# A change to a kernel

A Trainium2 kernel in raw Bass. Each change is traced through the code before it is run; then its result is given, and at the end why.

## The inputs

The reference program's inputs, by name, type and shape:

~~~text
L0_attn_x: float32 [4, 512, 512]
L0_attn_qkv: float32 [512, 1536]
L0_attn_o_proj: float32 [512, 512]
L0_attn_gamma: float32 [512]
L0_attn_beta: float32 [512]
L0_ffn_W1: float32 [2048, 512]
L0_ffn_W2: float32 [512, 2048]
L0_ffn_W3: float32 [2048, 512]
L1_attn_B: float32 [256, 512]
L1_attn_C: float32 [512, 256]
L1_attn_D: float32 [512]
L1_ffn_gate_w: float32 [1408, 512]
L1_ffn_up_w: float32 [1408, 512]
L1_ffn_down_w: float32 [512, 1408]
L1_ffn_gate_s: float32 [1408]
L1_ffn_up_s: float32 [1408]
L1_ffn_down_s: float32 [512]
~~~

## The kernel

This version passes the check below. Parts that the changes do not touch are left out, as marked.

~~~python
from contextlib import ExitStack
import numpy as np
import concourse.bass as bass
import concourse.mybir as mybir
from concourse.alu_op_type import AluOpType as ALU
F32 = mybir.dt.float32
F32R = mybir.dt.float32r
I32 = mybir.dt.int32
MAX = bass.bass_isa.ReduceOp.max
ACT = mybir.ActivationFunctionType
AX = mybir.AxisListType
P = 128
D = 512
KD = D // P
CH = 4
TOK = 512
TT = TOK // P
PT = 2 * TT
# ... lines 19 to 24 left out
KIB = 1024
UNITS = {"A": HA // P, "B": HB // P}
# ... lines 27 to 30 left out
W13_BASE = {"A": 0, "B": UNITS["A"], "S": UNITS["A"] + UNITS["B"]}
W2_BASE = {"A": 0, "B": BLOCKS["A"], "S": BLOCKS["A"] + BLOCKS["B"]}
PASSES = [("A", 0, 0), ("A", 0, 1), ("A", 2, 0), ("A", 2, 1), ("B", 3, 0), ("B", 3, 1), ("B", 5, 0), ("B", 5, 1)]
BEFORE_T, BEFORE_B, BEFORE_S = 2, 4, 6
# ... lines 35 to 37 left out
BX, BY, BZ, BW, BV, RING = 0, 1, 2, 3, 4, 5
# ... lines 39 to 41 left out
TWICE_IN, TURNED_EARLY = (12, 13, 14, 15), (13, 14, 15)
# ... lines 43 to 45 left out
LATE = {4: {}, 5: {0: (5, 6, 7)}, 6: {0: (1, 2), 1: (3,)}, 7: {0: (5, 6, 7)}}
FINISH = {4: {}, 5: {1: (0, 1), 2: (2, 3), 3: (4,), 4: (5, 6, 7)}, 6: {}, 7: {1: (0, 1), 2: (2, 3), 3: (4, 5, 6, 7)}}
STATS = {4: {0: (0, 1), 1: (2, 3), 2: (4, 5), 3: (6, 7)}, 5: {3: (0, 1, 2, 3), 4: (4, 5), 5: (None, None, 6, 7)},
# ... lines 49 to 53 left out
SWAPPED = (0, 2, 3)
BLOCK = 32
LANDED = 16 * 4
FIRST_CONVERSION = {5: 6, 6: 5, 7: 6}
TURNS = {4: (4, 5, 6, 7), 5: (5, 6, 7, 8), 6: (4, 5, 6, 7), 7: ()}
AHEAD = (0, 1, 2)
class Pass:
    def __init__(self, no, kind, li, pair, u0, v0, w2_0):
        self.no, self.kind, self.li, self.pair = no, kind, li, pair
        self.u0, self.v0, self.n, self.w2_0 = u0, v0, UNITS[kind], w2_0
# ... lines 64 to 67 left out
        self.turn_slots = TURNS.get(no, tuple(range(self.offset + 4, self.offset + 4 + PT // 2)))
        self.downs = [[] for _ in range(self.n + 1)]
        self.turns = [[] for _ in range(self.n + 1)]
class Plan:
    def __init__(self):
        self.passes, self.bank, self.free_by, self.user = [], {}, {}, {}
        self.lo_no, self.hid_set, self.w2_slot_free, self.before = {}, {}, {}, {}
        self.u = self.w2 = self.d = self.lo = self.uses = 0
        self.own, self.other, self.spare = [], [], 2
        self.turn = self.norm = PT
        self.norm_base = {}
        for no in range(len(PASSES)):
# ... lines 80 to 87 left out
        self.bank[key] = b = RING + 3 - banks + self.uses % banks
# ... lines 89 to 91 left out
    def add_pass(self, no):
        kind, li, pair = PASSES[no]
        ps = Pass(no, kind, li, pair, self.u, self.u + (no >= BEFORE_S), self.w2)
        self.passes.append(ps)
        if no not in (BEFORE_T - 1, len(PASSES) - 1):
            self.norm_base[no] = self.norm
            self.norm += PT
        tiles = {s: [] for s in range(ps.n + 1)}
# ... lines 100 to 104 left out
        for s in range(ps.n + 1):
            for g, i in tiles[s]:
                self.before[self.d] = newest.get(i)
                newest[i] = self.d
                if s == ps.n and kind == "B" and i < len(END_BANKS):
                    self.bank["d", self.d] = END_BANKS[i]
                    self.user[END_BANKS[i]] = ("d", self.d)
                    ps.downs[s].append((g, i, self.d))
                    self.d += 1
                else:
                    self.down(ps.downs[s], g, i, 3)
# ... lines 116 to 128 stand in the diff
                    self.turn += 1
        if kind == "B":
# ... lines 131 to 164 left out
        for what, c, tiles in STATE_ORDER:
# ... lines 166 to 182 left out
def build(nc, t):
    plan = Plan()
    passes = plan.passes
    w2_raw = nc.dram_tensor("w2_scratch", [HA // P, P, D], F32).ap()
    w13_kept = nc.dram_tensor("w13_kept", [W13_BASE["S"] + 1, P, 2 * 7 * 2 * P], F32).ap()
# ... lines 188 to 193 stand in the diff
        def sem(name):
            return ctx.enter_context(nc.semaphore(name))
# ... lines 196 to 203 left out
        def at(name, shape, dt, region, offset=0):
            return nc.alloc_sbuf_tensor_at(name, shape, dt, offset=where[region] + offset)
# ... lines 206 to 208 left out
        xs = at("xs", [P, 5, 2, TOK], F32, "xs")
        w13 = at("w13", [P, 2, 2, 14 * P], F32R, "w13")
        w2 = at("w2", [P, 4, 2, D], F32R, "w2")
        hid = at("hid", [P, 5, 2, TOK], F32R, "hid")
        hid_more = [at(f"hid_more{i}", [P, 2, TOK], F32R, "xs", (8 + 4 * i) * KIB) for i in range(2)]
        sg = at("sg", [P, 3, TOK], F32, "sg")
        xn = at("xn", [P, 4, D], F32, "xn")
# ... lines 216 to 225 left out
        LAST_W2 = W2_BASE["S"] + 1
# ... lines 227 to 229 left out
        q_hi = at("q_hi", [P, KD, TOK], F32R, "xc", 32 * KIB)
        q_lo = at("q_lo", [P, KD, TOK], F32R, "xc", 40 * KIB)
        v_hi = at("v_hi", [P, KD, D], F32R, "w2")
        v_lo = at("v_lo", [P, KD, D], F32R, "w2", 8 * KIB)
# ... lines 234 to 239 stand in the diff
        att_hi = [at(f"att_hi{i}", [P, KD, D], F32R, *att_at[i]) for i in range(4)]
        att_lo = [at(f"att_lo{i}", [P, KD, D], F32R, att_at[i][0], att_at[i][1] + 8 * KIB) for i in range(4)]
        fw_hi = [at(f"fw_hi{i}", [P, 4, D], F32R, *((("xc", 32 * KIB), ("w2", 0))[i])) for i in range(2)]
        fw_lo = [at(f"fw_lo{i}", [P, 4, D], F32R, *((("xc", 40 * KIB), ("w2", 8 * KIB))[i])) for i in range(2)]
        fw_tmp = at("fw_tmp", [P, 4, D], F32, "sp", 8 * KIB)
# ... lines 245 to 263 left out
        gamma, beta = small[:, 0:KD], small[:, KD:2 * KD]
# ... lines 265 to 286 left out
        ps_ = ctx.enter_context(nc.psum_tensor("psum", [P, 8, D], F32))
        def bank(b):
            return ps_[:, b, :]
# ... lines 290 to 297 left out
        kept13 = [sem(f"kept13_{i}") for i in range(2)]
        kept2 = [sem(f"kept2_{i}") for i in range(4)]
# ... lines 300 to 320 left out
        y_seeded, z_seeded, w_seeded, p5_kept, c22_ready = (sem("y_seeded"), sem("z_seeded"), sem("w_seeded"),
                                                            sem("p5_kept"), sem("c22_ready"))
        c11_read, c12_read, c21_read, c22_read = sem("c11_read"), sem("c12_read"), sem("c21_read"), sem("c22_read")
# ... lines 324 to 328 left out
        stats_ready, rstd_ready, xn_ready = sem("stats_ready"), sem("rstd_ready"), sem("xn_ready")
        swapped = sem("swapped")
        s_swapped, s_stored, s_in = sem("s_swapped"), sem("s_stored"), sem("s_in")
        turn_ready, turned, sums_ready = sem("turn_ready"), sem("turned"), sem("sums_ready")
        xc_hi_ready, xc_ready = sem("xc_hi_ready"), sem("xc_ready")
        skip_done, term_added = sem("skip_done"), sem("term_added")
        sn_ready, sturn_ready, s_hi_ready, s_ready = (sem("sn_ready"), sem("sturn_ready"), sem("s_hi_ready"),
# ... lines 336 to 343 stand in the diff
        att_done, att_added = sem("att_done"), sem("att_added")
        dve_step, pool_step, table_in = sem("dve_step"), sem("pool_step"), sem("table_in")
        freed = {"d": added, "n": turned, "s": s_ready}
# ... lines 347 to 361 stand in the diff
        for ps in passes[BEFORE_B:]:
# ... lines 363 to 411 left out
        def raw(n, r):
# ... lines 413 to 417 left out
        def w13_source(n):
            part = flat[:, 4:11, :] if odd(n) else flat[:, 1:8, :] if n < W13_BASE["S"] else flat[:, 0:7, :]
# ... lines 420 to 438 left out
        def s_tile(c, i):
            return xn[:, i, :] if c == 2 else y[:, i, :]
        def next_tile(c, i):
            return xn[:, i, :] if c == 0 else y[:, TT + i, :]
        def t_tile(n):
            h, j = n // 2, n % 2
# ... lines 445 to 452 stand in the diff
            if zero != "b":
# ... lines 454 to 462 left out
        def _(sp):
            def w13_part(v, block, cols, landed):
                sp.dma_start(w13[:, v % 2, 0, cols].bitcast(F32), w13_kept[block][:, cols]).then_inc(landed[v % 2], 16)
            def w13_load(v, block, second_before=None, with_low=True, low_before=False):
                if v < 2 * UNITS["A"]:
                    sp.wait_ge(kept13[block % 2], nth(block, 2))
                if block == W13_BASE["B"]:
                    for i in range(2):
                        sp.wait_ge(kept13[i], nth(W13_BASE["S"] - i, 2))
# ... lines 472 to 505 left out
            def flat_load(n):
                first, second = ((t["w1a"][n], t["w3a"][n]) if n < W13_BASE["B"] else (t["b"][0], t["b"][1])
                                 if n == W13_BASE["S"] else (t["gate"][n - W13_BASE["B"]], t["up"][n - W13_BASE["B"]]))
                landed, _ = raw_landed(n)
# ... lines 510 to 571 left out
            def turn_load(ps, k):
                c, cols = k // 2, slice(k % 2 * 2 * P, (k % 2 + 1) * 2 * P)
                sp.wait_ge(swapped, swaps_before(ps) + 2 * k + 2)
                if k:
                    sp.wait_ge(turn_in[ps.no], k * LANDED)
                elif SWAPPED.index(ps.no):
                    sp.wait_ge(*all_turned(SWAPPED[SWAPPED.index(ps.no) - 1] + 1))
                for a in range(P // BLOCK):
                    sp.dma_start(turn_scratch[:, :, :, a, :].rearrange("i b k t -> i (b k) t"),
                                 swap[a * BLOCK:(a + 1) * BLOCK, :, :, :, :].rearrange("p b k j i -> p (b k) (j i)")
                                 ).then_inc(turn_stored[ps.no], 16)
                sp.wait_ge(turn_stored[ps.no], (k + 1) * LANDED)
# ... lines 584 to 589 stand in the diff
                    rows = slice(h * P // BLOCK, (h + 1) * P // BLOCK)
# ... lines 591 to 593 left out
                sp.wait_ge(t_full, filled["v", 2, 1])
# ... lines 595 to 651 left out
            for ps in passes[1:]:
                if ps.no == BEFORE_T:
                    sp.wait_ge(mix_split_kept, 16 * len(MIX_IN))
                    sp.wait_ge(p4_done, T_UNITS)
                    for m in range(2):
                        sp.dma_start(mix_hi[m][:, :, :].rearrange("p k d -> p (k d)").bitcast(F32),
# ... lines 658 to 663 stand in the diff
                    early, late_low = ps.kind == "B" and s < 4, ps.kind == "B" and s in AHEAD
                    if s + 1 < ps.n:
                        w13_load(ps.v0 + s + 1, W13_BASE[ps.kind] + s + 1,
                                 ps.u0 + s - 1 if ps.kind == "B" and s else None, not early,
# ... lines 668 to 681 left out
                    if ps.no in SWAPPED and s in ps.norms:
                        turn_load(ps, ps.norms.index(s))
                    if ps.no == 1:
                        if s == 0:
                            sp.dma_start(half_down_s[:, :], t["down_s"]).then_inc(hds_in, 16)
                        if 1 <= s <= UNITS["B"] + 1:
# ... lines 688 to 694 stand in the diff
            for c in range(2):
                sp.wait_ge(x_final, 2 * PT + (c + 1) * TT)
                sp.dma_start(t["out"][:, c * TT:(c + 1) * TT, :], x[:, c * TT:(c + 1) * TT, :]).then_inc(out_done, 16)
            for i in range(PT):
                by_pool = sum(k <= i for k in FINISHED_BY_POOL)
                if i in FINISHED_BY_POOL:
                    sp.wait_ge(x_ended, by_pool)
                else:
                    sp.wait_ge(x_final, 3 * PT + i + 1 - by_pool)
                sp.dma_start(t["out"][:, PT + i, :], x[:, PT + i, :]).then_inc(out_done, 16)
            sp.wait_ge(out_done, 16 * (2 + PT))
        @block.tensor
        def _(pe):
# ... lines 708 to 742 left out
            def turn(source, b):
                for k in range(KD):
                    last = pe.transpose(ps_[:, b, k * P:(k + 1) * P], source[:, k * P:(k + 1) * P], ident[:, :])
                return last
            def bank_free(kind, n):
                user = plan.free_by[kind, n]
                if user:
                    pe.wait_ge(freed[user[0]], user[1] + 1)
# ... lines 751 to 759 left out
            def rest_wait(ps, s):
                v = ps.v0 + s
                pe.wait_ge(w13_rest_in[v % 2], nth(v - passes[1].v0, 2))
            def weights_wait(ps, s, exact):
# ... lines 764 to 766 left out
                else:
                    pe.wait_ge(w13_in[v % 2], nth(v - passes[1].v0, 2))
                    if ps.kind == "A":
                        rest_wait(ps, s)
                    if not exact:
                        pe.wait_ge(w13_lo_in[v % 2], nth(v - passes[1].v0, 2))
# ... lines 773 to 780 stand in the diff
                    pe.wait_ge(tanh_ready, 2 * CH)
                if after_ternary(ps, s):
                    pe.wait_ge(added, ended_before(ps, END_BANKS.index(BX)))
                if u:
                    pe.wait_ge(c11_read, u)
# ... lines 786 to 788 left out
            def fifth_product(ps, s, exact):
                u = ps.u0 + s
                weights_wait(ps, s, exact)
                if u:
                    pe.wait_ge(p5_kept, u)
# ... lines 794 to 800 left out
                if after_ternary(ps, s):
                    pe.wait_ge(added, ended_before(ps, END_BANKS.index(BV)))
# ... lines 803 to 838 left out
            def group_wait(ps, g):
                for b in ps.groups[g]:
# ... lines 841 to 843 left out
                    else:
                        pe.wait_ge(w2_in[n % 4], nth(n - BLOCKS["A"], 4))
            def down(ps, g, i, d, exact):
                onto = ps.kind == "B" and g == len(ps.groups) - 1
                if onto:
                    pe.wait_ge(seeded, seeds_before(ps) + SEED_ORDER.index(i) + 1)
# ... lines 850 to 854 left out
            def fill(ps, tiles, exact):
                g = len(ps.groups) - 2
                group_wait(ps, g)
                for i in tiles:
                    pe.wait_ge(seeded, seeds_before(ps) + SEED_ORDER.index(i) + 1)
                    last = group(ps, g, i, plan.bank["d", ps.downs[-1][i][2]], False, False, exact,
                                 i == FILL_ORDER[0])
                if tiles[-1] == FILL_ORDER[-1]:
# ... lines 863 to 878 stand in the diff
                        if ps.kind == "B":
                            fill(ps, FILL_ORDER[:1], exact)
                        second_half(ps, s, exact)
                        turn_tiles(ps, s)
                    if ps.no == 0 and s == 2:
# ... lines 884 to 896 stand in the diff
                for g, i, d in ps.downs[ps.n]:
                    down(ps, g, i, d, exact)
            def state_up(c, j):
                b, v, m = 2 * (c % 2) + j, S_UNIT, s_blocks(c).start
                if c < 2:
                    pe.wait_ge(xc_ready, conv_base(BEFORE_S) - 4 + 2 * c + 2)
                    if j == 0:
                        pe.wait_ge(c11_read, S_UNIT)
# ... lines 905 to 908 left out
                        pe.wait_ge(added, ended_before(passes[BEFORE_S], END_BANKS.index(BZ if c else BY)))
# ... lines 910 to 912 left out
                if c == 0 and j == 0:
                    pe.wait_ge(w13_in[v % 2], nth(v - passes[1].v0, 2))
                    pe.wait_ge(w13_rest_in[v % 2], nth(v - passes[1].v0, 2))
                    pe.wait_ge(w13_lo_in[v % 2], nth(v - passes[1].v0, 2))
# ... lines 917 to 958 left out
            def pair_wait(key):
                w = t_use[key]
                if w >= 2:
                    pe.wait_ge(t_free, w - 1)
                return w % 2 * 2
# ... lines 964 to 992 left out
            def attend(c, i):
                if i % 2 == 0:
                    pe.wait_ge(t_free, t_use["v", c, i // 2] + 1)
                pe.wait_ge(p_ready, TT * c + i + 1)
                for k in range(i + 1):
                    ks = slice(k * P, (k + 1) * P)
                    h = p_at(c, i)
# ... lines 1000 to 1015 stand in the diff
                pe.wait_ge(mix_in[0], 32)
# ... lines 1017 to 1019 left out
                for c in range(CH):
                    v_pair(c, 0)
                    pe.wait_ge(t_free, t_use["q", c, 1] + 1)
                    if c == 0:
                        pe.wait_ge(p5_kept, T_UNITS)
# ... lines 1025 to 1034 left out
                            attend(c, i)
                        break
# ... lines 1037 to 1049 stand in the diff
            def start_turns(c):
                for i in range(TT):
                    n = TT * c + i
                    pe.wait_ge(xn_ready, n + 1)
# ... lines 1054 to 1057 left out
                    turn(xn[:, i, :], (BV if c else BX) + i).then_inc(turn_ready, 1)
# ... lines 1059 to 1090 left out
        def _(act):
            copy, AF = nc.scalar.activation, ACT
# ... lines 1093 to 1152 left out
            def w13_split(n):
# ... lines 1154 to 1161 left out
                else:
                    if n == W13_BASE["B"]:
                        act.wait_ge(xc_ready, 14)
                    else:
                        act.wait_ge(kept13[(n - 1) % 2], nth(n - 1, 2))
                    out = prep13[:, 0, :]
                copy(out, w13_source(n), AF.Copy).then_inc(w13_hi_ready, 1)
            def w2_split(n):
                act.wait_ge(w2raw_in[n % 2], nth(n, 2))
                if n < BLOCKS["A"]:
                    if n == 0:
                        act.wait_ge(fw_full, 16)
                    if n >= 4:
                        act.wait_ge(down_ready, plan.w2_slot_free[n] + 1)
                        act.wait_ge(kept2[n % 4], nth(n - 4, 4))
                    out = w2[:, n % 4, 0, :]
                else:
                    if n == LAST_W2:
                        act.wait_ge(w13_ready, W13_BASE["S"] + 1)
                    elif n > BLOCKS["A"]:
                        act.wait_ge(kept2[(n - 1) % 4], nth(n - 1, 4))
                    out = (prep2_last if n == LAST_W2 else prep2)[:, 0, :]
                copy(out, w2_in_raw[:, n % 2, :], AF.Copy).then_inc(w2_hi_ready, 1)
            def low_parts(k):
                act.wait_ge(w13_ready, W13_BASE["B"] + k + 1)
                act.wait_ge(w2_ready, W2_BASE["B"] + k + 1)
                parts = [prep13[:, 1, 0:7 * P], prep13[:, 1, 7 * P:], prep2[:, 1, :]]
                for i, part in enumerate(parts):
                    if k or i:
# ... lines 1191 to 1221 stand in the diff
            def seed_y(u):
                act.wait_ge(p1_done, u + 1)
# ... lines 1224 to 1227 left out
                copy(bank(BY), bank(BX), AF.Copy).then_inc(y_seeded, 1)
            def keep_p5(u, ps=None):
# ... lines 1230 to 1241 left out
                copy(own(u), bank(BV), AF.Copy).then_inc(p5_kept, 1)
# ... lines 1243 to 1280 left out
            def seed_w(u):
# ... lines 1282 to 1286 left out
                copy(bank(BW), bank(BY), AF.Copy).then_inc(w_seeded, 1)
            def silu_c12(ps, s):
# ... lines 1289 to 1292 left out
                if u == S_UNIT:
                    act.wait_ge(skip_done, 2 * PT)
                copy(other(u), bank(BZ), AF.Silu, scale=gate_scale(ps, s)).then_inc(c12_read, 1)
            def up_slot(ps, s):
# ... lines 1297 to 1308 left out
                if u == 0:
                    convert(ps, 5)
                    convert(ps, 6)
# ... lines 1312 to 1325 stand in the diff
                    if s > 1:
                        low_parts(s - 2)
# ... lines 1328 to 1335 stand in the diff
                    if ps.no == 0 and s == ps.norms[0]:
                        act.wait_ge(mix_split_kept, 32)
                    norm_pair(ps, ps.norms.index(s))
# ... lines 1339 to 1344 left out
                    fw_scale(3, 3)
                if ps.no == 1 and s == UNITS["B"] + 1:
# ... lines 1347 to 1373 stand in the diff
                    user, n = plan.free_by["d", d]
                    act.wait_ge(freed[user], n + 1)
                else:
                    reader = {BX: c11_read, BV: p5_kept, BZ: c12_read, BY: c22_ready, BW: c21_read}[plan.bank["d", d]]
                    act.wait_ge(reader, ps.u0 + ps.n)
                act.wait_ge(added, plan.before[d] + 1)
                copy(bank(plan.bank["d", d]), y[:, i, :], AF.Copy).then_inc(seeded, 1)
# ... lines 1381 to 1385 left out
            def ternary_slot(ps, s):
                u, last, ahead = ps.u0 + s, s == ps.n - 1, s in AHEAD
                if after_ternary(ps, s):
                    act.wait_ge(added, ended_before(ps, END_BANKS.index(BY)))
# ... lines 1390 to 1498 left out
            def pair_hi(key, dst):
                w = t_use[key]
                act.wait_ge(t_full, filled[key])
                for i in range(2):
                    copy(dst[:, 2 * key[2] + i, :], bank(w % 2 * 2 + i), AF.Copy).then_inc(att_hi_ready, 1)
            def numerators(c, i):
# ... lines 1505 to 1508 left out
                copy(sg[:, i % 2, 0:n], ps_[:, 4 + i, 0:n], AF.Exp, bias=negmax[:, i:i + 1], scale=SCORE_SCALE,
                     accum_out=rowsum[:, i:i + 1]).then_inc(exp_ready, 1)
            def p_hi(c, i):
                act.wait_ge(p_full, TT * c + i + 1)
                if i >= 2 and c + 1 < CH:
# ... lines 1514 to 1536 stand in the diff
                pair_hi(("q", 0, 1), q_hi)
                for c in range(CH):
# ... lines 1539 to 1554 left out
                    if not more:
                        convert(passes[BEFORE_T], 1)
                        convert(passes[BEFORE_T], 2)
# ... lines 1558 to 1571 stand in the diff
                    if more:
                        pair_hi(("q", c + 1, 1), q_hi)
                    if c == 2:
                        convert(passes[BEFORE_T], 0)
# ... lines 1576 to 1578 left out
            copy(low_max[:, 1:2], minus_half[:, 0:1], AF.Silu).then_inc(table_in, 1)
            act.wait_ge(had_in, 16)
            copy(had, had_raw[:, :], AF.Copy).then_inc(had_ready, 1)
            copy(neg_had, had_raw[:, :], AF.Copy, scale=-1.0).then_inc(had_ready, 1)
# ... lines 1583 to 1634 left out
        def _(pool):
# ... lines 1636 to 1724 left out
            for k in FINISHED_BY_POOL:
                _, i, d = passes[-1].downs[-1][k]
# ... lines 1727 to 1729 left out
        def _(dve):
            tt = nc.vector.tensor_tensor
# ... lines 1732 to 1737 left out
            def norm_stats(tiles=range(TT)):
                c = events[0] % CH
                if tiles[0] == 0 and events[0]:
                    dve.wait_ge(stats_ready, events[0])
                for i in tiles:
                    last = nc.vector.bn_stats(stats[:, i, :], x[:, c * TT + i, :])
                link(last)
                for i in tiles:
                    last = nc.vector.bn_aggr(meanvar[:, c * TT + i, :], stats[:, i, :])
                if tiles[-1] == TT - 1:
                    last.then_inc(stats_ready, 1)
                    events[0] += 1
# ... lines 1750 to 1889 left out
            def gated_second(ps, s):
                u, scale = ps.u0 + s, up_scale(ps, s)
# ... lines 1892 to 1895 left out
            def gated_first(ps, s):
                u, scale = ps.u0 + s, up_scale(ps, s)
                dve.wait_ge(c11_read, u + 1)
# ... lines 1899 to 1904 left out
            def second_stats(h):
                dve.wait_ge(fn_ready, 2 * h + 2)
                if h:
                    dve.wait_ge(stats2_ready, h)
                for j in range(2):
                    last = nc.vector.bn_stats(stats2[:, j, :], first_norm_tile(h, j))
                link(last)
                if h:
                    dve.wait_ge(rstd2_ready, h)
# ... lines 1914 to 1926 stand in the diff
                if u == 0:
# ... lines 1928 to 1933 left out
                elif ps.no == 0 and s + 1 < UNITS["A"]:
# ... lines 1935 to 1944 stand in the diff
                        convert(following, 1)
# ... lines 1946 to 1951 left out
                for k, (g, i, d) in enumerate(ps.downs[s]):
                    add_tile(ps, g, i, d)
                    if k == (TT - 1 if ps.no == 0 else 1):
# ... lines 1955 to 1963 stand in the diff
                    middle(ps, s, at)
# ... lines 1965 to 1975 left out
                if not last:
# ... lines 1977 to 1980 left out
                    if u == 1:
# ... lines 1982 to 1987 stand in the diff
                if ps.no == 0 and s != 1 and s + 2 < UNITS["A"]:
# ... lines 1989 to 2008 left out
            def tail(ps):
                following, m = follower(ps), 4
                tiles = ps.downs[ps.n]
# ... lines 2012 to 2017 left out
            def extra(ps, s, n):
                late, final, tiles = (table[ps.no].get(s, ()) for table in (LATE, FINISH, STATS))
# ... lines 2020 to 2100 left out
            def ternary_end(ps):
                tiles, m = ps.downs[-1], 2
# ... lines 2103 to 2130 left out
            def state_add(c, i):
                _, tile, d = plan.s_downs[c][i]
# ... lines 2133 to 2197 left out
            def pair_lo(key, dst_hi, dst_lo):
# ... lines 2199 to 2203 left out
                last.then_inc(t_free, 1)
# ... lines 2205 to 2212 left out
            def p_lo(c, i):
# ... lines 2214 to 2217 left out
                tt(hid[:, h, 1, 0:n], ps_[:, 4 + i, 0:n], hid[:, h, 0, 0:n], ALU.subtract).then_inc(p_ready, 1)
            def attended(c, i):
                link(nc.vector.reciprocal(rowinv[:, i:i + 1], rowsum[:, i:i + 1]))
                at_x = x[:, c * TT + i, :]
                dve.wait_ge(att_done, TT * c + i + 1)
# ... lines 2223 to 2237 stand in the diff
                    dve.wait_ge(xn_ready, 2 * PT + TT * c + i + 1)
# ... lines 2239 to 2246 stand in the diff
                pair_lo(("q", 0, 1), q_hi, q_lo)
                for c in range(CH):
# ... lines 2249 to 2251 left out
                        maxima(c, i)
                    p_lo(c, 0)
# ... lines 2254 to 2261 stand in the diff
                    pair_lo(("v", c, 1), v_hi, v_lo)
                    if not more:
# ... lines 2264 to 2270 left out
                        convert(passes[BEFORE_T], 5)
                        attended(c, 3)
                        break
# ... lines 2274 to 2287 stand in the diff
                    attended(c, 2)
                    pair_lo(("q", c + 1, 1), q_hi, q_lo)
# ... lines 2290 to 2390 left out
~~~

## The check

Each version is built for the chip and then run in the instruction-level simulator with its race detector on. The run must end, and the outputs must be finite and agree with the reference within bounds. A version can fail by a data race, a semaphore race, a deadlock, NaN or inf, wrong values, a read of memory that it has not written, or a refusal by the build. The simulator fills memory that was never written with NaN and refuses most reads of bytes that still belong to an earlier tile.

## Change 1, to the kernel above

~~~diff
--- before.py
+++ after.py
@@ -116,13 +116,7 @@
                 if i == PT - 1:
                     for b in ps.groups[g]:
                         self.w2_slot_free[self.w2 + b + 4] = self.d - 1
-            if no == BEFORE_T - 1:
-                if s in TURNED_EARLY:
-                    for j, b in enumerate((BV, BX)):
-                        n = 2 * TURNED_EARLY.index(s) + j
-                        self.bank["t", n] = b
-                        ps.turns[s].append((n, n))
-            elif no < len(PASSES) - 1 and no not in SWAPPED and s in ps.turn_slots:
+            if BEFORE_T <= no < len(PASSES) - 1 and no not in SWAPPED and s in ps.turn_slots:
                 for j in range(2):
                     self.use(("n", self.turn), 3)
                     ps.turns[s].append((self.turn, 2 * ps.turn_slots.index(s) + j))
@@ -188,6 +182,7 @@
     w2_kept = nc.dram_tensor("w2_kept", [W2_BASE["S"] + 2, P, 2 * D], F32).ap()
     turn_scratch = nc.dram_tensor("turn_scratch", [BLOCK, P // BLOCK, KD, P // BLOCK, 2 * BLOCK], F32).ap()
     s_scratch = nc.dram_tensor("s_scratch", [2, KD, 2 * P // BLOCK, BLOCK, P // BLOCK, 2 * BLOCK], F32).ap()
+    x_scratch = nc.dram_tensor("x_scratch", [2, KD, P // BLOCK, BLOCK, P // BLOCK, 2 * BLOCK], F32).ap()
     mix_raw = nc.dram_tensor("mix_raw", [2, P, KD * D], F32).ap()
     mix_kept = nc.dram_tensor("mix_kept", [2, P, 2, KD * D], F32).ap()
     with ExitStack() as ctx:
@@ -234,6 +229,8 @@
         xt_hi = [at(f"xt_hi{i}", [P, KD, TOK], F32R, r) for i, r in enumerate(("xs", "sp"))]
         xt_lo = [at(f"xt_lo{i}", [P, KD, TOK], F32R, r, 8 * KIB) for i, r in enumerate(("xs", "sp"))]
         xnb = at("xnb", [P, 4, D], F32, "hid", 8 * KIB)
+        xt_swap = [at(f"xt_swap{i}", [P, KD, P // BLOCK, BLOCK, 2], F32, "xn", 4 * i * KIB) for i in range(2)]
+        xt_raw = [at(f"xt_raw{i}", [P, KD, 2 * P], F32, *((("xs", 16 * KIB), ("hid", 16 * KIB))[i])) for i in range(2)]
         s_swap = at("s_swap", [P, 2, KD, P // BLOCK, BLOCK, 2], F32, "hid", 8 * KIB)
         att_raw = [at(f"att_raw{i}", [P, KD, D], F32, *((("xc", 48 * KIB), ("w13", 16 * KIB))[i])) for i in range(2)]
         att_at = [("xc", 0), ("xc", 16 * KIB), ("w13", 0), ("hid", 0)]
@@ -336,8 +333,9 @@
                                                       sem("s_ready"))
         fn_ready, stats2_ready, rstd2_ready = sem("fn_ready"), sem("stats2_ready"), sem("rstd2_ready")
         xnb_ready, y_added = sem("xnb_ready"), sem("y_added")
-        tt_ready, affine_ready, xt_hi_ready, xt_ready = (sem("tt_ready"), sem("affine_ready"), sem("xt_hi_ready"),
-                                                         sem("xt_ready"))
+        affine_ready, xt_hi_ready, xt_ready = sem("affine_ready"), sem("xt_hi_ready"), sem("xt_ready")
+        xt_swapped = sem("xt_swapped")
+        xt_stored, xt_in = [sem(f"xt_stored{i}") for i in range(2)], [sem(f"xt_in{i}") for i in range(2)]
         t_full, t_free, att_hi_ready = sem("t_full"), sem("t_free"), sem("att_hi_ready")
         score_ready, max_ready, exp_ready, p_full, p_ready = (sem("score_ready"), sem("max_ready"), sem("exp_ready"),
                                                               sem("p_full"), sem("p_ready"))
@@ -347,15 +345,11 @@
         T_UNITS = passes[BEFORE_T].u0
         T_DOWNS = plan.downs_before_t
         S_UNIT, S_W2 = plan.s_unit, plan.s_w2
-        t_use = {("x", 1, 1): 0, ("q", 0, 0): 1, ("q", 0, 1): 2}
+        t_use = {("q", 0, 0): 0, ("q", 0, 1): 1}
         for c in range(CH):
-            extra = {0: [("x", 2, 0), ("q", 1, 0), ("x", 2, 1), ("q", 1, 1)],
-                     1: [("x", 3, 0), ("q", 2, 0), ("x", 3, 1), ("q", 2, 1)],
-                     2: [("q", 3, 0), ("q", 3, 1)], 3: []}[c]
-            for key in [("v", c, 0), ("v", c, 1)] + extra:
+            for key in [("v", c, 0), ("v", c, 1)] + [("q", c + 1, j) for j in range(2) if c + 1 < CH]:
                 t_use[key] = len(t_use)
-        products = [key for key in t_use if key[0] in "qv"]
-        filled = {key: n + 1 for n, key in enumerate(products)}
+        filled = {key: n + 1 for n, key in enumerate(t_use)}
         def nth(n, slots):
             return 16 * (n // slots + 1)
         last_nth, landed = {}, [0, 0]
@@ -445,8 +439,20 @@
             return xn[:, 2 + j, :] if h < 4 else xnb[:, 2 * (h % 2) + j, :]
         def p_at(c, i):
             return i % 2 if c + 1 < CH else i
+        def first_norm_half(h):
+            return 0 if h < 4 else h % 2
         def first_norm_tile(h, j):
-            return xn[:, j, :] if h < 4 else xn[:, 2 * (h % 2) + j, :]
+            return xn[:, 2 * first_norm_half(h) + j, :]
+        def stored(h):
+            return xt_stored[h % 2], 16 * (h // 2 + 1)
+        def raw_half(h):
+            return h % 2 if h >= 4 else 0
+        def raw_loads(h):
+            return LANDED * sum(raw_half(i) == raw_half(h) for i in range(h + 1))
+        def xt_cols(tile, h):
+            return tile[h // 2 % 2][:, :, h % 2 * 2 * P:(h % 2 + 1) * 2 * P].rearrange("p k (i t) -> p k i t", i=2)
+        def raw_cols(h):
+            return xt_raw[raw_half(h)][:, :, :].rearrange("p k (t i) -> p k i t", i=2)
         block = ctx.enter_context(nc.Block())
         def three(pe, out, a_hi, a_lo, b_hi, b_lo, start, stop, zero=None, onto=False):
             pe.matmul(out, a_hi, b_hi, start=start, stop=False, skip_group_check=onto)
@@ -584,6 +590,24 @@
                 for b in range(P // BLOCK):
                     sp.dma_start(xs[b * BLOCK:(b + 1) * BLOCK, 2 * c:2 * c + 2, :, cols].rearrange("p h k t -> p (h k) t"),
                                  turn_scratch[:, b, :, :, :].rearrange("i k a t -> i k (a t)")).then_inc(turn_in[ps.no], 16)
+            def xt_store(h):
+                sp.wait_ge(xt_swapped, 2 * h + 2)
+                if h >= 2:
+                    sp.wait_ge(xt_in[raw_half(h - 2)], raw_loads(h - 2))
+                sp.dma_start(x_scratch[h % 2].rearrange("k a i b t -> (a i) k (b t)"),
+                             xt_swap[first_norm_half(h)][:, :, :, :, :].rearrange("p k b t j -> p k (b t j)")
+                             ).then_inc(xt_stored[h % 2], 16)
+            def xt_load(h):
+                if h:
+                    sp.wait_ge(xt_ready, 2 * (h if h <= 4 else h - 1))
+                else:
+                    sp.wait_ge(kept2[(LAST_W2 - 1) % 4], nth(LAST_W2 - 1, 4))
+                sp.wait_ge(*stored(h))
+                for b in range(P // BLOCK):
+                    sp.dma_start(xt_raw[raw_half(h)][b * BLOCK:(b + 1) * BLOCK, :, :].rearrange(
+                                     "p k (a t) -> p (k a) t", t=2 * BLOCK),
+                                 x_scratch[h % 2][:, :, :, b, :].rearrange("k a i t -> i (k a) t")
+                                 ).then_inc(xt_in[raw_half(h)], 16)
             def s_turn(c):
                 for h in range(2):
                     sp.wait_ge(s_swapped, TT * c + 2 * h + 2)
@@ -658,6 +682,11 @@
                                      mix_kept[m][:, 0, :]).then_inc(mix_in[m], 16)
                         sp.dma_start(mix_lo[m][:, :, :].rearrange("p k d -> p (k d)").bitcast(F32),
                                      mix_kept[m][:, 1, :]).then_inc(mix_in[m], 16)
+                    for h in (4, 6):
+                        for i in range(2):
+                            xt_store(h + i)
+                        for i in range(2):
+                            xt_load(h + i)
                     for c in range(2):
                         s_turn(c)
                 for s in range(ps.n):
@@ -688,7 +717,12 @@
                             w13_out(W13_BASE["B"] + s - 1)
                             w2_out(W2_BASE["B"] + s - 1)
                             if s == UNITS["B"] + 1:
+                                xt_store(0)
                                 w2_out(LAST_W2)
+                                xt_load(0)
+                        elif s in TWICE_IN:
+                            xt_store(TWICE_IN.index(s))
+                            xt_load(TWICE_IN.index(s))
                     if ps.no == BEFORE_S - 1 and s == 1:
                         sp.wait_ge(xc_ready, conv_base(ps.no) + 7)
                         sp.dma_start(skip_row[:, :], t["skip_d"]).then_inc(skip_in, 16)
@@ -773,8 +807,6 @@
             def first_product(ps, s, exact):
                 u = ps.u0 + s
                 weights_wait(ps, s, exact)
-                if ps.no == BEFORE_T - 1 and s - 1 in TURNED_EARLY:
-                    pe.wait_ge(xt_ready, 2 * TURNED_EARLY.index(s - 1) + 2)
                 if ps.no == BEFORE_T and s == 0:
                     pe.wait_ge(t_free, len(t_use))
                 if ps.no == BEFORE_S and s == 0:
@@ -863,16 +895,10 @@
                     last.then_inc(fill_done, 1)
             def turn_tiles(ps, s):
                 for n, tile in ps.turns[s]:
-                    if ps.no == BEFORE_T - 1:
-                        pe.wait_ge(p5_kept if plan.bank["t", n] == BV else c11_read, ps.u0 + s + 1)
-                        pe.wait_ge(xnb_ready, n + 1)
-                        turn(t_tile(n), plan.bank["t", n]).then_inc(tt_ready, 1)
-                    else:
-                        bank_free("n", n)
-                        pe.wait_ge(xn_ready, plan.norm_base[ps.no] + tile + 1)
-                        turn(xn[:, tile % 4, :], plan.bank["n", n]).then_inc(turn_ready, 1)
+                    bank_free("n", n)
+                    pe.wait_ge(xn_ready, plan.norm_base[ps.no] + tile + 1)
+                    turn(xn[:, tile % 4, :], plan.bank["n", n]).then_inc(turn_ready, 1)
             def run(ps, exact=False):
-                early = ps.no == BEFORE_T - 1
                 for s in range(ps.n):
                     first_half(ps, s, exact)
                     if s == ps.n - 1:
@@ -884,13 +910,10 @@
                         pe.wait_ge(fw_out, 16)
                     if ps.no == BEFORE_T and s == 2:
                         pe.wait_ge(att_added, CH * TT)
-                    for k, (g, i, d) in enumerate(ps.downs[s]):
+                    for g, i, d in ps.downs[s]:
                         down(ps, g, i, d, exact)
-                        if early and k == 0 and s < ps.n - 1:
-                            turn_tiles(ps, s)
                     if s < ps.n - 1:
-                        if not early:
-                            turn_tiles(ps, s)
+                        turn_tiles(ps, s)
                         second_half(ps, s, exact)
                 if ps.kind == "B":
                     fill(ps, FILL_ORDER[1:], exact)
@@ -1000,16 +1023,10 @@
                     last = three(pe, bank(4 + i), hid[:, h, 0, ks], hid[:, h, 1, ks], v_hi[:, k, :], v_lo[:, k, :],
                                  k == 0, k == i)
                 last.then_inc(att_done, 1)
-            def x_turn(c, h):
-                b, n = pair_wait(("x", c, h)), TT * c + 2 * h
-                pe.wait_ge(xnb_ready, n + 2)
-                turn(t_tile(n), b)
-                turn(t_tile(n + 1), b + 1).then_inc(tt_ready, 2)
             def attention():
                 pe.wait_ge(c11_read, T_UNITS)
                 pe.wait_ge(c22_ready, T_UNITS)
-                pe.wait_ge(xt_ready, 2 * len(TURNED_EARLY))
-                x_turn(1, 1)
+                pe.wait_ge(xt_ready, TT)
                 pe.wait_ge(w_seeded, T_UNITS)
                 pe.wait_ge(c12_read, T_UNITS)
                 pe.wait_ge(c21_read, T_UNITS)
@@ -1037,13 +1054,9 @@
                     attend(c, 0)
                     attend(c, 1)
                     p_transpose(c, 2)
-                    if c < 2:
-                        x_turn(c + 2, 0)
                     pe.wait_ge(xt_ready, TT * (c + 2))
                     q_pair(c + 1, 0)
                     p_transpose(c, 3)
-                    if c < 2:
-                        x_turn(c + 2, 1)
                     attend(c, 2)
                     q_pair(c + 1, 1)
                     attend(c, 3)
@@ -1191,31 +1204,34 @@
                         act.wait_ge(low_ready, 3 * k + i)
                     copy(low_abs[:, 0:D if i == 2 else 7 * P], part.bitcast(F32), AF.Abs,
                          accum_out=low_sum[:, 3 * k + i:3 * k + i + 1]).then_inc(low_ready, 1)
-            affined = [0]
-            def affine(tiles):
+            def xt_high(h):
+                raw = xt_raw[raw_half(h)]
+                act.wait_ge(xt_in[raw_half(h)], raw_loads(h))
                 for k in range(KD):
-                    part = ps_[:, tiles, k * P:(k + 1) * P]
-                    last = copy(part, part, AF.Identity, bias=beta[:, k:k + 1], scale=gamma[:, k:k + 1])
+                    last = copy(raw[:, k, :], raw[:, k, :], AF.Identity, bias=beta[:, k:k + 1], scale=gamma[:, k:k + 1])
                 last.then_inc(affine_ready, 1)
-                affined[0] += 1
-                act.wait_ge(affine_ready, affined[0])
-            def xt_high(n, b):
-                c, i = n // TT, n % TT
-                copy(xt_hi[c % 2][:, :, i * P:(i + 1) * P], bank(b).rearrange("p (k t) -> p k t", k=KD),
-                     AF.Copy).then_inc(xt_hi_ready, 1)
+                act.wait_ge(affine_ready, h + 1)
+                if h == 0:
+                    act.wait_ge(kept13[W13_BASE["S"] % 2], nth(W13_BASE["S"], 2))
+                    act.wait_ge(kept2[(LAST_W2 - 1) % 4], nth(LAST_W2 - 1, 4))
+                if h == 2:
+                    act.wait_ge(kept2[LAST_W2 % 4], nth(LAST_W2, 4))
+                copy(xt_cols(xt_hi, h), raw_cols(h), AF.Copy).then_inc(xt_hi_ready, 1)
             def first_norm(h):
                 before = h if h < 5 else h - 1
                 if before:
                     act.wait_ge(y_added, 2 * before)
                     act.wait_ge(stats2_ready, before)
-                if h >= 4:
-                    act.wait_ge(tt_ready, PT)
+                if h == 5:
+                    act.wait_ge(xt_swapped, 2 * 4)
+                elif h:
+                    act.wait_ge(*stored(h - 1 if h < 5 else h - 2))
                 for j in range(2):
                     normalise(CH + h // 2, 2 * (h % 2) + j, first_norm_tile(h, j)).then_inc(fn_ready, 1)
             def second_norm(h):
                 act.wait_ge(rstd2_ready, h + 1)
                 if 0 < h < 4 or h >= 6:
-                    act.wait_ge(tt_ready, 2 * h if h < 4 else 2 * h - 2)
+                    act.wait_ge(xt_swapped, 2 * h if h < 4 else 2 * h - 2)
                 for j in range(2):
                     copy(t_tile(2 * h + j), first_norm_tile(h, j), AF.Identity, bias=shift2[:, 2 * (h % 2) + j:2 * (h % 2) + j + 1],
                          scale=rstd2[:, 2 * (h % 2) + j:2 * (h % 2) + j + 1]).then_inc(xnb_ready, 1)
@@ -1312,14 +1328,16 @@
                     fw_scale(3, 1)
                 elif ps.no == 0 and s + 1 < UNITS["A"]:
                     w13_split(s + 1)
-                if ps.no == BEFORE_T - 1 and s in TWICE_IN:
-                    first_norm(TWICE_IN.index(s))
+                if ps.no == BEFORE_T - 1 and s == TWICE_IN[0]:
+                    first_norm(0)
                 if preparing and s == 1:
                     w13_split(W13_BASE["B"])
                 if last and following:
                     convert(following, 0)
                     convert(following, 1)
                 silu_c11(ps, s)
+                if ps.no == BEFORE_T - 1 and s in TWICE_IN[1:]:
+                    first_norm(TWICE_IN.index(s))
                 if ps.no == 0 and s > 1:
                     w2_split(s)
                 if preparing:
@@ -1328,8 +1346,8 @@
                         w13_split(W13_BASE["B"] + s - 1)
                     w2_split(W2_BASE["B"] + s - 1)
                 if ps.no == BEFORE_T - 1:
-                    if not last:
-                        turned_early(ps, s)
+                    if s in TURNED_EARLY and not last:
+                        xt_high(TURNED_EARLY.index(s))
                     if s in TWICE_IN and not last:
                         second_norm(TWICE_IN.index(s))
                 elif s in ps.norms:
@@ -1347,27 +1365,17 @@
                     w2_split(LAST_W2)
                 if ps.no == 0 and s in MIX_IN:
                     mix_high(MIX_IN.index(s))
+                if last and ps.no == BEFORE_T - 1:
+                    second_norm(TWICE_IN.index(s))
                 if last:
                     hid_high(u, 0)
                     if following:
                         convert(following, 3)
                     if ps.no == BEFORE_T - 1:
-                        turned_early(ps, s)
+                        xt_high(TURNED_EARLY.index(s))
                     act.wait_ge(down_ready, ps.downs[s][-1][2] + 1)
                 if u != 1:
                     hid_high(u, 1)
-                if last and ps.no == BEFORE_T - 1:
-                    second_norm(TWICE_IN.index(s))
-            def turned_early(ps, s):
-                for n, _ in ps.turns[s]:
-                    b = plan.bank["t", n]
-                    act.wait_ge(tt_ready, n + 1)
-                    affine(b)
-                    if n == 0:
-                        act.wait_ge(kept13[W13_BASE["S"] % 2], nth(W13_BASE["S"], 2))
-                        act.wait_ge(kept2[(LAST_W2 - 1) % 4], nth(LAST_W2 - 1, 4))
-                        act.wait_ge(kept2[LAST_W2 % 4], nth(LAST_W2, 4))
-                    xt_high(n, b)
             def seed(ps, i):
                 _, _, d = ps.downs[-1][i]
                 if plan.bank["d", d] >= RING:
@@ -1514,23 +1522,18 @@
                     act.wait_ge(att_done, TT * c + i - 1)
                 n = (i + 1) * P
                 copy(hid[:, p_at(c, i), 0, 0:n], ps_[:, 4 + i, 0:n], AF.Copy).then_inc(att_hi_ready, 1)
-            def x_turn(c, h):
-                b, n = t_use["x", c, h] % 2 * 2, TT * c + 2 * h
-                act.wait_ge(tt_ready, n + 2)
-                affine(slice(b, b + 2))
-                for j in range(2):
-                    xt_high(n + j, b + j)
             def s_norm(c):
                 for i in range(TT):
                     if c == 0:
                         act.wait_ge(y_added, 2 * PT)
                         act.wait_ge(stats2_ready, PT)
-                        act.wait_ge(xnb_ready, 2 * PT)
+                        act.wait_ge(*stored(PT - 2))
+                        act.wait_ge(*stored(PT - 1))
                     else:
                         act.wait_ge(s_swapped, i + 1)
                     normalise(2 * CH + c, i, xn[:, i, :]).then_inc(xn_ready, 1)
             def attention():
-                x_turn(1, 1)
+                xt_high(3)
                 pair_hi(("q", 0, 0), q_hi)
                 first_norm(4)
                 first_norm(5)
@@ -1558,14 +1561,14 @@
                     pair_hi(("v", c, 1), v_hi)
                     p_hi(c, 2)
                     if c < 2:
-                        x_turn(c + 2, 0)
+                        xt_high(2 * c + 4)
                     if c == 2:
                         s_norm(1)
                     if more:
                         pair_hi(("q", c + 1, 0), q_hi)
                     p_hi(c, 3)
                     if c < 2:
-                        x_turn(c + 2, 1)
+                        xt_high(2 * c + 5)
                     if c == 0:
                         first_norm(6)
                         first_norm(7)
@@ -1914,13 +1917,17 @@
                 for j in range(2):
                     last = nc.vector.bn_aggr(meanvar2[:, j, :], stats2[:, j, :])
                 last.then_inc(stats2_ready, 1)
-            def xt_low(n, b):
-                c, i = n // TT, n % TT
-                dve.wait_ge(xt_hi_ready, n + 1)
-                early = 2 * len(TURNED_EARLY)
-                dve.wait_ge(affine_ready, n + 1 if n < early else early + (n - early) // 2 + 1)
-                return tt(xt_lo[c % 2][:, :, i * P:(i + 1) * P], bank(b).rearrange("p (k t) -> p k t", k=KD),
-                          xt_hi[c % 2][:, :, i * P:(i + 1) * P], ALU.subtract).then_inc(xt_ready, 1)
+            def xt_swap_pair(h, tiles=(0, 1)):
+                dve.wait_ge(y_added, 2 * h + 2)
+                for j in tiles:
+                    dve.wait_ge(xnb_ready, 2 * h + 2)
+                    nc.vector.transpose(xt_swap[first_norm_half(h)][:, :, :, :, j],
+                                        t_tile(2 * h + j).rearrange("p (k b t) -> p k b t", k=KD, b=P // BLOCK)
+                                        ).then_inc(xt_swapped, 1)
+            def xt_low(h):
+                dve.wait_ge(xt_hi_ready, h + 1)
+                dve.wait_ge(affine_ready, h + 1)
+                tt(xt_cols(xt_lo, h), raw_cols(h), xt_cols(xt_hi, h), ALU.subtract).then_inc(xt_ready, 2)
             def up_slot(ps, s):
                 u, following, last = ps.u0 + s, follower(ps), s == ps.n - 1
                 early, preparing = ps.no == BEFORE_T - 1, ps.no == 1 and 1 <= s <= UNITS["B"] + 1
@@ -1935,10 +1942,12 @@
                     w13_split(s + 1)
                 if u == 1:
                     w13_sums(s + 2)
-                if early and s in TWICE_IN:
-                    second_stats(TWICE_IN.index(s))
+                if early and s == TWICE_IN[0]:
+                    second_stats(0)
                 if preparing and s == 1:
                     w13_split(W13_BASE["B"])
+                if early and last:
+                    second_stats(TWICE_IN.index(s))
                 if last:
                     if following:
                         convert(following, 0)
@@ -1955,9 +1964,12 @@
                         middle(ps, s, at)
                     if last and k % 2 and following:
                         convert(following, 2 + k // 2)
-                    if early and ps.turns[s] and k >= 2:
-                        n, _ = ps.turns[s][k - 2]
-                        xt_low(n, plan.bank["t", n])
+                    if early and s in TWICE_IN[1:] and not last and k == 0:
+                        second_stats(TWICE_IN.index(s))
+                    if early and s in TURNED_EARLY and k == TT - 1:
+                        xt_low(TURNED_EARLY.index(s))
+                    if early and last and k < 2:
+                        xt_swap_pair(TWICE_IN.index(s), (k,))
                 if last:
                     hid_low(u, 1)
                 if not ps.downs[s]:
@@ -1982,6 +1994,8 @@
                         w2_split(0)
                         w2_split(1)
                     hid_low(u, 1)
+                    if early and s in TWICE_IN:
+                        xt_swap_pair(TWICE_IN.index(s))
                     if swapping and ps.no == 0:
                         swap_pair(ps, ps.norms.index(s))
                     hid_low(u, 0)
@@ -2223,15 +2237,9 @@
                 dve.wait_ge(y_added, TT * c + i + 1)
                 nc.vector.scalar_tensor_tensor(at_x, bank(4 + i), rowinv[:, i:i + 1], at_x, ALU.mult,
                                                ALU.add).then_inc(att_added, 1)
-            def x_turn(c, h):
-                b, n = t_use["x", c, h] % 2 * 2, TT * c + 2 * h
-                xt_low(n, b)
-                xt_low(n + 1, b + 1)
-                dve.wait_ge(xt_ready, n + 2)
-                dve.engine_nop().then_inc(t_free, 1)
             def s_turn(c):
                 if c == 0:
-                    dve.wait_ge(tt_ready, 2 * PT)
+                    dve.wait_ge(xt_swapped, 2 * PT)
                 else:
                     dve.wait_ge(s_stored, 32)
                 for i in range(TT):
@@ -2239,8 +2247,8 @@
                     nc.vector.transpose(s_swap[:, i // 2, :, :, :, i % 2],
                                         xn[:, i, :].rearrange("p (k b t) -> p k b t", k=KD, b=P // BLOCK)).then_inc(s_swapped, 1)
             def attention():
-                x_turn(1, 1)
                 norm_stats()
+                xt_low(3)
                 pair_lo(("q", 0, 0), q_hi, q_lo)
                 second_stats(4)
                 second_stats(5)
@@ -2254,8 +2262,9 @@
                     p_lo(c, 1)
                     if c == 2:
                         s_turn(0)
-                    if c == 0:
-                        norm_stats()
+                    if c < 2:
+                        xt_swap_pair(2 * c + 4)
+                        xt_swap_pair(2 * c + 5)
                     if c == 3:
                         for m in range(1, 3):
                             convert(passes[BEFORE_T], m)
@@ -2274,14 +2283,16 @@
                     attended(c, 0)
                     attended(c, 1)
                     p_lo(c, 2)
+                    if c == 0:
+                        norm_stats()
                     if c < 2:
-                        x_turn(c + 2, 0)
+                        xt_low(2 * c + 4)
                     if c == 2:
                         s_turn(1)
                     pair_lo(("q", c + 1, 0), q_hi, q_lo)
                     p_lo(c, 3)
                     if c < 2:
-                        x_turn(c + 2, 1)
+                        xt_low(2 * c + 5)
                     if c == 0:
                         second_stats(6)
                         second_stats(7)
~~~

### Trace

1. Hunks in order.
   - Plan: the pass 1 turns on banks BV and BX go.
   - DRAM: `x_scratch` [2, 4, 4, 32, 4, 64] is new.
   - SBUF: `xt_swap` (two of 4 KiB over `xn`) and `xt_raw` (4 KiB at `xs`+16 KiB, 4 KiB at `hid`+16 KiB) are new.
   - Semaphores: `tt_ready` goes; `xt_swapped`, `xt_stored[2]` and `xt_in[2]` come.
   - `t_use` loses its "x" keys.
   - SP gains `xt_store` and `xt_load`.
   - PE loses its x turns and waits `xt_ready` at `TT`.
   - ACT gets `xt_high`, and first and second norms move.
   - DVE gets `xt_swap_pair` and a new `xt_low`; `norm_stats` moves.

2. Layout. Does the path through DRAM give the true transpose? The DVE transpose works on 32×32 blocks, so `xt_swap[32q+i, k, b, t, j]` holds tile j, token 32q+t, feature 128k+32b+i. The store `"k a i b t -> (a i) k (b t)"` puts it at [k, q, i, b, 2t+j]. The load for b writes partition 32b+i, column 64q+2t+j. `raw_cols`, `"p k (t i) -> p k i t"`, reads column 2·token+j as [j, token], and `xt_cols` has two tiles of 128 columns at 256·(h%2). Shapes are [128, 4, 2, 128] on both sides. The (a i) merge has strides 8192 = 32·256, and (k a) has 32768 = 4·8192. The values are right.

3. Bytes. `xt_swap` is 4·4·32·2·4 = 4096 B, so half 0 is `xn[:, 0:2]` and half 1 `xn[:, 2:4]`. `xt_raw` is 4·256·4 = 4096 B. `xs` and `hid` are 5·2·512·4 = 20 KiB, so both raws are their fifth slots. `xt_hi[0]` and `xt_lo[0]` fill `xs` 0..16 KiB and do not meet raw 0. `p_at` stays in `hid` slots 0..3, and `xnb` and `s_swap` in 8..16 KiB.

4. Raw counts. Half 0 takes h = 0, 1, 2, 3, 4, 6 with totals 64, 128, 192, 256, 320, 384; half 1 takes 5 and 7 with 64 and 128. `xt_load(1)` waits `xt_ready` 2, `xt_load(4)` waits 8, `xt_load(6)` waits 10 (h = 4 consumed), `xt_load(7)` waits 12 (h = 5 consumed). Could two loads mix on one semaphore? Each reload follows an `xt_low` that followed the full count of the previous load, so no intermediate value is ambiguous. That meets the Trainium skill's DMA warning about two transfers in flight on one semaphore.

5. Scratch reuse. `xt_store(2)` waits `xt_in[0]` 64, `xt_store(6)` waits 320, `xt_store(7)` waits `xt_in[1]` 64. Each load waits `stored(h)`: 16, 32, 48, 64 per parity. The DMA page says only the completion semaphore orders dependent DMAs; both directions have one.

6. `xn` reuse. Does swap h overwrite a first norm still being read? It waits `y_added` 2h+2 and `xnb_ready` 2h+2, and the statistics reads, earlier on DVE, are waited for by `link(last)`. First norms 1..4 wait `stored(h-1)`; h = 5 enters `xn[:, 2:4]`, last read by swaps 0..3, and waits `xt_swapped` 8; h = 6 waits `stored(4)` and h = 7 `stored(5)`. `s_norm(0)` waits stored 6 and 7. Second norms wait 2, 4, 6, and for h = 6, 7 wait 10 and 12, the counts after swaps 4 and 5. This closes.

7. Removed `tt_ready` waits also proved PE progress. First norm 4 used to wait on a PE turn in attention, after PE's last reads of `hid` slots 2 and 3, where `xnb` lies. ACT now runs `pair_hi(("q", 0, 0), q_hi)` first; its `t_full` wait needs a PE attention matmul, and the tensor page says matmuls complete in order. The `hid` reads are done.

8. Likewise `xt_high(4)` overwrites `xt_hi[0]` of chunk 0. ACT has just passed `p_hi(0, 2)`, which waits `p_full` 3; PE issues that transpose after the `v_pair` calls and the chunk's scores. `xt_high(5)` follows `p_hi(0, 3)`, and c = 1 repeats this on `xt_hi[1]`. DVE's low part waits on the high part.

9. `xt_load(5)` writes `hid` slot 4. It waits `xt_ready` 8, raised by `xt_low(3)` in attention, after DVE has added the last down tiles of pass 1, so PE has finished reading. `xt_load(0)` writes `xs`+16 KiB after `kept2` of `LAST_W2 - 1`; the placement of `prep2` is left out.

10. Slot 12 and 13 progress. DVE swap 0 at the end of slot 12 gives `xt_swapped` 2; SP stores, keeps `LAST_W2` and loads. ACT in slot 13 runs `silu_c11`, then first norm 1 on `stored(0)`, then `xt_high(0)` on `xt_in[0]` 64. DVE takes `second_stats(1)` at k = 0, `xt_low(0)` at k = 3, then swap 1. SP at s = 13 has already issued the w13 load for 14 before it blocks on `xt_swapped` 4. Slot 14 is the same with 6 and 128. This needs `UNITS["B"] + 1` to be 12; the constant is left out, but store 0 stands only there.

11. Last slot, the tightest place. DVE at k = 0 blocks on `xnb_ready` 8, while `middle` is at k = 1. Does ACT need `middle` before `second_norm(3)`? The second norm stands before `hid_high(u, 0)`. PE runs `second_half` before the downs of this slot, and DVE reaches `middle` only after adding downs 0 and 1, so the second half cannot need `middle` in the passing version either. ACT therefore reaches the second norm. `xt_high(2)` follows `hid_high(u, 0)` and precedes the `down_ready` wait, and DVE needs it at k = 3, past `middle`. Load 2 came at s = 14. No cycle shows.

12. Attention progress. SP load 3 waits `xt_ready` 6 (slot 15), then `xt_high(3)` and `xt_low(3)` make 8. PE starts at 4 = tiles 0..3, enough for chunk 0. Swaps 4 and 5 follow `p_lo(0, 1)`; SP stores both, then loads both; ACT takes 4 after `p_hi(0, 2)`. PE then waits 8, and at c = 1 it waits 12, met by lows 4 and 5 in c = 0. Stores 6 and 7 need swaps at c = 1; `s_turn(0)` at c = 2 waits 16 = all swaps, raised by DVE itself.

13. Banks and counts. `t_use` order q00, q01, v00, v01, q10, q11 matches the order of `pair_lo`, each raising `t_free` once. First use of banks 0..3 follows `c11_read`, `c22_ready`, `w_seeded`, `c12_read` and `c21_read`. `filled` now numbers every key, all of which raise `t_full`.

14. `norm_stats` at c = 0 moves past `attended(0, 0..1)`, yet still precedes ACT's first norm 6. Four more semaphores are used net; the total cannot be formed. Pool's queue is left out, and its waits were not edited.

15. Nothing followed to a failure. The riskiest new access is swap 3 at k = 0 of the last slot, closed by `second_norm(3)` standing before `hid_high(u, 0)`; next is the overwrite of `xt_hi[0]`, closed by the `p_full` wait. The remaining risk is in unseen Pool order and region tables. The forecast is a pass.

Verdict before the run: it passes the check (chance of passing: 73 in 100).

### Result

The version passed the check.

## Why change 1 passed

A near version failed with a semaphore race:

~~~text
SemaphoreRace: SP (I-685) waits for semaphore $238 xt_stored >= 80, which can be met by SP (I-679) (incremented it to 80) and also by SP (I-682) (incremented it to 96): on hardware the wait may pass after either.
~~~

From that version to this one:

~~~diff
--- before.py
+++ after.py
@@ -335,5 +335,6 @@
         xnb_ready, y_added = sem("xnb_ready"), sem("y_added")
         affine_ready, xt_hi_ready, xt_ready = sem("affine_ready"), sem("xt_hi_ready"), sem("xt_ready")
-        xt_swapped, xt_stored, xt_in = sem("xt_swapped"), sem("xt_stored"), [sem(f"xt_in{i}") for i in range(2)]
+        xt_swapped = sem("xt_swapped")
+        xt_stored, xt_in = [sem(f"xt_stored{i}") for i in range(2)], [sem(f"xt_in{i}") for i in range(2)]
         t_full, t_free, att_hi_ready = sem("t_full"), sem("t_free"), sem("att_hi_ready")
         score_ready, max_ready, exp_ready, p_full, p_ready = (sem("score_ready"), sem("max_ready"), sem("exp_ready"),
@@ -443,4 +444,6 @@
         def first_norm_tile(h, j):
             return xn[:, 2 * first_norm_half(h) + j, :]
+        def stored(h):
+            return xt_stored[h % 2], 16 * (h // 2 + 1)
         def raw_half(h):
             return h % 2 if h >= 4 else 0
@@ -594,5 +597,5 @@
                 sp.dma_start(x_scratch[h % 2].rearrange("k a i b t -> (a i) k (b t)"),
                              xt_swap[first_norm_half(h)][:, :, :, :, :].rearrange("p k b t j -> p k (b t j)")
-                             ).then_inc(xt_stored, 16)
+                             ).then_inc(xt_stored[h % 2], 16)
             def xt_load(h):
                 if h:
@@ -600,5 +603,5 @@
                 else:
                     sp.wait_ge(kept2[(LAST_W2 - 1) % 4], nth(LAST_W2 - 1, 4))
-                sp.wait_ge(xt_stored, 16 * (h + 1))
+                sp.wait_ge(*stored(h))
                 for b in range(P // BLOCK):
                     sp.dma_start(xt_raw[raw_half(h)][b * BLOCK:(b + 1) * BLOCK, :, :].rearrange(
@@ -1223,5 +1226,5 @@
                     act.wait_ge(xt_swapped, 2 * 4)
                 elif h:
-                    act.wait_ge(xt_stored, 16 * (h if h < 5 else h - 1))
+                    act.wait_ge(*stored(h - 1 if h < 5 else h - 2))
                 for j in range(2):
                     normalise(CH + h // 2, 2 * (h % 2) + j, first_norm_tile(h, j)).then_inc(fn_ready, 1)
@@ -1525,5 +1528,6 @@
                         act.wait_ge(y_added, 2 * PT)
                         act.wait_ge(stats2_ready, PT)
-                        act.wait_ge(xt_stored, 16 * PT)
+                        act.wait_ge(*stored(PT - 2))
+                        act.wait_ge(*stored(PT - 1))
                     else:
                         act.wait_ge(s_swapped, i + 1)
~~~

The easiest place to break is the loop `for h in (4, 6)`. SP issues `xt_store(4)` and `xt_store(5)` back to back, then `xt_load(4)`.

In the near version both stores raised the single `xt_stored`, and the load waited `16 * (h + 1)` = 80. The message says that wait can be met by I-679 (to 80) or I-682 (to 96). Only `xt_store` raises `xt_stored`, by 16 each time, so these are stores 4 and 5; the only SP wait at 80 is the one in `xt_load(4)`, so that is I-685. The rule behind the message: a wait must not be meetable by an increment it did not count, unless that increment is ordered after the wait or after the increments that the wait counted. The Trainium skill's DMA page agrees. Two DMAs in flight on one semaphore can fill each other's count, and a later DMA is not ordered after an earlier DMA's writes even on one queue.

Now `stored(h)` returns `xt_stored[h % 2], 16 * (h // 2 + 1)`. Store 4 brings semaphore 0 to 48 and store 5 brings semaphore 1 to 48. The next store of the same parity cannot overlap: `xt_store` waits `xt_in[raw_half(h - 2)]` at `raw_loads(h - 2)`, and the load of h-2 was issued only after `stored(h - 2)`. So each semaphore has one store in flight.

ACT's waits follow the split. `first_norm(6)` takes `stored(4)`, where the near version used the same 80, and `s_norm(0)` takes both parities.

The trace in hindsight. The forecast was right. Step 5 decided it: it lists 16, 32, 48, 64 per parity and the `xt_in` waits before the reuses by stores 2, 6 and 7. It uses them only for the scratch data. The question of two transfers on one semaphore is put in step 4 for the loads alone, so why stores 4 and 5 need two semaphores is never said.

Step 14's "still precedes ACT's first norm 6" is a guess, since no printed wait is quoted for it. Steps 9 and 10 rest on left-out lines, as they say (`prep2`, `UNITS["B"]`), and step 14 leaves Pool's queue unseen. Steps 8, 11 and 13 lean on unprinted bodies of `v_pair`, `middle` and the `t_full` increments. The result settles these doubts for the simulator; nothing here was run on a chip.

To carry over. When a change issues two DMAs back to back and then waits for the first alone, check that they raise different semaphores, and that a later DMA on the same semaphore is issued only after a wait that implies the earlier one completed. DMAs that are only ever waited for as a group, at their full total, may share one, as the four in `xt_load` do.
